# A change to a kernel

A Trainium2 kernel in raw Bass. Each change is traced through the code before it is run; then its result is given, and at the end why.

## The inputs

The reference program's inputs, by name, type and shape:

~~~text
x: float32 [16, 64, 512]
ctx_4096: float32 [16, 64, 512]
pos_BxS2: int32 [16, 64]
mask_BxSxS2_ik0: int32 [16, 64, 64]
L0_xattn_Wq: float32 [64, 64]
L0_xattn_bq: float32 [64]
L0_xattn_Wk: float32 [64, 64]
L0_xattn_bk: float32 [64]
L0_xattn_Wv: float32 [64, 64]
L0_xattn_bv: float32 [64]
L0_xattn_Wo: float32 [64, 64]
L0_xattn_bo: float32 [64]
L0_ffn_gate_w: float32 [512, 8]
L0_ffn_expert_w: float32 [8, 512, 512]
L1_ffn_gate_w: float32 [512, 8]
L1_ffn_up_w: float32 [512, 1024]
L1_ffn_down_w: float32 [1024, 512]
L1_ffn_fc1_w: float32 [512, 256]
L1_ffn_fc2_w: float32 [256, 512]
L1_ffn_expert_w: float32 [256, 256]
L1_ffn_ln_gamma: float32 [512]
L1_ffn_ln_beta: float32 [512]
L2_xattn_Wq: float32 [512, 4096]
L2_xattn_Wk: float32 [512, 1024]
L2_xattn_Wv: float32 [512, 1024]
L2_xattn_Wo: float32 [4096, 512]
L2_ffn_weight: float32 [512, 512]
L2_ffn_bias: float32 [512]
L2_ffn_centroids: float32 [64, 512]
L2_ffn_assignments: int32 [512]
L3_xattn_Wq: float32 [512, 512]
L3_xattn_bq: float32 [512]
L3_xattn_Wk: float32 [512, 512]
L3_xattn_bk: float32 [512]
L3_xattn_Wv: float32 [512, 512]
L3_xattn_bv: float32 [512]
L3_xattn_interference: float32 [16, 4, 4]
L3_xattn_amp: float32 [1]
L3_xattn_Wo: float32 [512, 512]
L3_xattn_bo: float32 [512]
L3_ffn_c1_w: float32 [16, 512]
L3_ffn_c2_w: float32 [1792, 16]
L3_ffn_w1: float32 [1792, 512]
L3_ffn_w2t: float32 [1792, 512]
~~~

## The kernel

This version passes the check below. Parts that the changes do not touch are left out, as marked.

~~~python
from contextlib import ExitStack
import numpy as np
import concourse.bass as bass
from concourse import mybir
F32 = mybir.dt.float32
F32R = mybir.dt.float32r
I32 = mybir.dt.int32
U32 = mybir.dt.uint32
ALU = mybir.AluOpType
ACT = mybir.ActivationFunctionType
AX = mybir.AxisListType.X
P = 128
B, S, D = 16, 64, 512
NT = B * S // P
# ... lines 15 to 35 left out
def constants():
    k = np.arange(P)
    parts = {
        "ident": np.eye(P),
# ... lines 40 to 63 left out
def lay_out(i):
# ... lines 65 to 73 left out
    a = {"x": chunked(x), "c": chunked(c), "ct": chunked(c.T), "const": constants()[0]}
# ... lines 75 to 108 left out
X, XT, CT, C, CONST = 0, 4096, 8192, 12288, 16384
CONST_AT = constants()[1]
NCONST = (max(b for _, b in CONST_AT.values()) + 7) // 8 * 8
SMALL = CONST + NCONST
# ... lines 113 to 125 left out
class Machine:
    def __init__(self, nc, ctx, dram, out):
        self.nc, self.ctx, self.dram, self.out = nc, ctx, dram, out
        self.at = (nc.sbuf_base + 31) // 32 * 32
        self.A = self.buf("arena", 0, R)
        self.plain, self.split, self.words = None, None, 0
        self.bank = ctx.enter_context(nc.psum_tensor("banks", [P, 8, 512], F32))
        self.spare, self.fresh = [], 156
        self.vector_self, self.vector_own = self.sem("vector_self"), 0
        self.half_set, self.var_done, self.rstd_done, self.xn_done = (
            self.sem(n) for n in ("half_set", "var_done", "rstd_done", "xn_done"))
        self.turned, self.xt_done = self.sem("turned"), self.sem("xt_done")
    def sem(self, name, total=None):
        if self.fresh:
            self.fresh -= 1
            s = Sem(self.ctx.enter_context(self.nc.semaphore(name)), 0, total)
        else:
            old = self.spare.pop(0)
            s = Sem(old.sem, old.base + old.total, total)
        if total:
            self.spare.append(s)
        return s
    def buf(self, name, at, words, dtype=F32):
        assert at + words <= WORDS and at % 8 == 0
        return self.nc.alloc_sbuf_tensor_at(name, [P, words], dtype, offset=self.at + 4 * at)
    def use(self, name, words, split=0):
        self.words = words
        self.plain = self.buf(name, R, words)
        self.split = self.buf(name + "_split", R + words, split, F32R) if split else None
    def f(self, at, n, *shape):
        if at < R:
            t = self.A[:, at:at + n]
        elif at < R + self.words:
            t = self.plain[:, at - R:at - R + n]
        else:
            return self.r(at, n, *shape).bitcast(F32)
        return shaped(t, shape)
    def r(self, at, n, *shape):
        at -= R + self.words
        assert at >= 0
        return shaped(self.split[:, at:at + n], shape)
    def const(self, name):
        lo, hi = CONST_AT[name]
        return self.A[:, CONST + lo:CONST + hi]
    def load(self, sp, to, src, sem, part=P):
        sp.dma_start(self.f(to, src.shape[-1])[0:part, :], src).then_inc(sem.sem, 16)
    def own(self, v, ins):
        ins.then_inc(self.vector_self.sem, 1)
        self.vector_own += 1
        v.wait_ge(*self.vector_self(self.vector_own))
    def moments(self, v, norm, t):
        f = self.f
        self.own(v, v.bn_stats(f(STAT + 6 * t, 6), f(X + t * D, D)))
        ins = v.bn_aggr(f(MEAN + 2 * t, 2), f(STAT + 6 * t, 6))
        if t % 4 == 3:
            self.own(v, ins)
            var = f(MEAN + 2 * (t - 3), 8, 4, 2)[:, :, 1]
            v.tensor_scalar(f(RSTD + t - 3, 4), var, EPS, None, ALU.add).then_inc(self.var_done.sem, 1)
    def rsqrt(self, g, norm):
        if norm == 0:
            g.wait_ge(*self.half_set(1))
        for h in range(2):
            self.rsqrt_half(g, norm, h)
    def rsqrt_half(self, g, norm, h):
        f = self.f
        g.wait_ge(*self.var_done(2 * norm + h + 1))
        g.tensor_tensor(f(RSTD + 4 * h, 4), f(RSTD + 4 * h, 4), f(HALVES, 4), ALU.pow).then_inc(self.rstd_done.sem, 1)
    def scale(self, v, norm, xn):
        f = self.f
        for t in range(NT):
            if t % 4 == 0:
                v.wait_ge(*self.rstd_done(2 * norm + t // 4 + 1))
            v.tensor_scalar(f(xn + t * D, D), f(X + t * D, D), f(MEAN + 2 * t, 1), f(RSTD + t, 1), ALU.subtract,
                            ALU.mult).then_inc(self.xn_done.sem, 1)
def mm(pe, dst, lhsT, rhs, k=0, n=1):
    return pe.matmul(dst, lhsT=lhsT, rhs=rhs, start=(k == 0), stop=(k == n - 1))
def mm3(pe, dst, lhsT, rhs, k, n):
# ... lines 203 to 208 stand in the diff
    return s
def spread(t, count, step, n):
    return bass.AP(t.tensor, t.offset, [list(t.ap[0]), [step, count], [1, n]])
def attn0(m):
    f, A, bank, dram = m.f, m.A, m.bank, m.dram
    m.use("window", 2 * NT * KW + (1 + WIN) * D, 2 * WIN * D)
    K0, V0 = R, R + NT * KW
    TOP, PROD = V0 + NT * KW, CT
    DOTS = TOP + D
    ATT = DOTS + WIN * D
    AV, SLOTS, SUM = DOTS, 8, PROD + 2048
    seltr = m.buf("selt_split", CT, NT * P, F32R)
    w0_in, const_in = m.sem("w0_in", 16), m.sem("const_in", 16)
    x_in, c_in = [m.sem(f"x_in{h}", 16) for h in range(2)], [m.sem(f"c_in{h}", 16) for h in range(2)]
    pads_set, proj_mm, proj_out = (m.sem(n, k) for n, k in (("pads_set", 5), ("proj_mm", 24), ("proj_out", 24)))
    prod_v, prod_g, dots_mm, dots_out, max_done = (
        m.sem(n, k) for n, k in (("prod_v", 48), ("prod_g", 48), ("dots_mm", 128), ("dots_out", 16), ("max", 16)))
    sub_done, exp_done, sum_mm, sum_done, att_done, hi_done, low_done = (
        m.sem(n, 4) for n in ("sub", "exp0", "sum_mm", "sum_done", "att", "att_hi", "att_low"))
    selt_done, wide_mm, av_done, pair_done, out_mm = (
        m.sem(n, k) for n, k in (("selt_done", 1), ("wide_mm", 64), ("av_done", 64), ("pair_done", 32), ("out0_mm", 32)))
    add_done = m.sem("add0_done", NT)
    ON_V, ON_G = ((0, 2), (4, 6), (7,)), (1, 3, 5)
    Q_BANK = {0: 0, 2: 1, 4: 2, 6: 3, 7: 4}
    TURN = (0, 2, 1, 4, 6, 3, 7, 5)
    PAIRS = ((0, 2), (1, 3), (4, 6), (5, 7))
    todo = ([("k", t) for t in range(NT)] + [("v", t) for t in range(4)] + [("q", t) for t in range(NT)]
            + [("v", t) for t in range(4, NT)])
    place, ring = {}, 0
    for what, t in todo:
        if what == "k" and t < 5:
            place[what, t] = t
        elif what == "q" and t in Q_BANK:
            place[what, t] = Q_BANK[t]
        else:
            place[what, t], ring = 5 + ring % 3, ring + 1
    cuts = [slice(c * P, (c + 1) * P) for c in range(4)]
    scale0 = HD0 ** -0.5
    bias0 = f(W0 + 4 * P, 4)
    dots = f(DOTS, WIN * D, WIN, D)
    hi, lo = m.r(ATT, WIN * D, WIN, D), m.r(ATT + WIN * D, WIN * D, WIN, D)
    def over_w(at, cut):
        return f(at, D)[:, cut].unsqueeze(1).broadcast_to([P, WIN, P])
    def sync(sp):
        m.load(sp, W0, dram["w0"], w0_in)
        for h in range(2):
            m.load(sp, C + h * 2048, dram["c"][:, h * 2048:(h + 1) * 2048], c_in[h])
        for h in range(2):
            m.load(sp, X + h * 2048, dram["x"][:, h * 2048:(h + 1) * 2048], x_in[h])
        m.load(sp, CONST, dram["const"], const_in)
    def tensor(pe):
        pe.wait_ge(*w0_in(16))
        for n, (what, t) in enumerate(todo):
            b = place[what, t]
            earlier = [i for i in range(n) if place[todo[i]] == b]
            if earlier:
                pe.wait_ge(*proj_out(earlier[-1] + 1))
            if what == "q":
                pe.wait_ge(*m.xn_done(t + 1))
            else:
                pe.wait_ge(*c_in[t // 4](16))
            mm(pe, bank[:, b, :], f(W0 + "qkv".index(what) * P, P),
               f((XT if what == "q" else C) + t * D, D)).then_inc(proj_mm.sem, 1)
        pe.wait_ge(*const_in(16))
        pe.wait_ge(*proj_out(24))
        at = CONST + CONST_AT["selw"][0] + P - 16
        begun = set()
        for w in range(WIN):
            if w >= 3:
                pe.wait_ge(*max_done(w - 2))
            for t in TURN:
                if t in ON_G:
                    pe.wait_ge(*prod_g(w * 3 + ON_G.index(t) + 1))
                else:
                    pe.wait_ge(*prod_v(w * 3 + [t in ts for ts in ON_V].index(True) + 1))
                sel = A[:, at - 16 * (t % 2):at - 16 * (t % 2) + 32]
                second = (w, t // 2) in begun
                begun.add((w, t // 2))
                pe.matmul(bank[t // 2 * 32:t // 2 * 32 + 32, 5 + w % 3, :], lhsT=sel, rhs=f(PROD + t * D, D),
                          start=not second, stop=second).then_inc(dots_mm.sem, 1)
        for c, cut in enumerate(cuts):
            pe.wait_ge(*exp_done(c + 1))
# ... lines 291 to 296 stand in the diff
            p = k // 8
            pe.wait_ge(*pair_done(k + 1))
            if k % 8 == 0 and p >= 2:
                pe.wait_ge(*add_done(2 * (p - 1)))
            for i in range(2):
                s = mm(pe, bank[:, 4 + p % 2 * 2 + i, :], f(W0 + 3 * P, P), f(AV + (2 * k % SLOTS * 2 + i) * D, D),
                       k % 8, 8)
            s.then_inc(out_mm.sem, 1)
        for n in range(4 * WIN):
            p, w = n // WIN, n % WIN
            if n >= 2:
                pe.wait_ge(*av_done(n - 1))
            for x, part in enumerate((hi, lo)):
                for i, t in enumerate(PAIRS[p]):
                    rows = slice(t // 2 * 32, t // 2 * 32 + 32)
                    s = pe.matmul(bank[:, n % 2 * 2 + i, :], lhsT=seltr[rows, t * P:(t + 1) * P], rhs=part[rows, w, :],
                                  start=x == 0, stop=x == 1)
            s.then_inc(wide_mm.sem, 1)
            if n % 2 and n >= 5:
                to_out((n - 5) // 2)
        to_out(30)
        to_out(31)
    def vector(v):
        def scale(t):
            if t % 4 == 0:
                v.wait_ge(*m.rstd_done(t // 4 + 1))
            v.tensor_scalar(f(XT + t * D, D), f(X + t * D, D), f(MEAN + 2 * t, 1), f(RSTD + t, 1), ALU.subtract,
                            ALU.mult).then_inc(m.xn_done.sem, 1)
        def top(w):
            v.wait_ge(*dots_out(w + 1))
            if w:
                v.wait_ge(*max_done(w))
            else:
                v.wait_ge(*pads_set(5))
            v.tensor_tensor(f(TOP, D), bank[:, 5 + w % 3, :], f(TOP, D), ALU.max).then_inc(max_done.sem, 1)
        v.wait_ge(*x_in[0](16))
        for t in range(4):
            m.moments(v, 0, t)
        v.wait_ge(*x_in[1](16))
        m.moments(v, 0, 4)
        for t in range(4):
            scale(t)
        for t in range(5, NT):
            m.moments(v, 0, t)
        for t in range(4, NT):
            scale(t)
        v.wait_ge(*pads_set(4))
        for w in range(WIN):
            for i, ts in enumerate(ON_V):
                t, n = ts[0], len(ts)
                if w == 0:
                    v.wait_ge(*proj_out(todo.index(("q", ts[-1])) + 1))
                else:
                    v.wait_ge(*dots_mm(NT * (w - 1) + TURN.index(ts[-1]) + 1))
                step = ts[-1] - t
                v.tensor_tensor(spread(f(PROD + t * D, D), n, step * D, D), bank[:, Q_BANK[t]:Q_BANK[t] + n, :],
                                spread(f(K0 + t * KW + w, D), n, step * KW, D), ALU.mult).then_inc(prod_v.sem, 1)
                if i == 1 and w:
                    top(w - 1)
        top(WIN - 1)
        v.wait_ge(*max_done(WIN))
        for cut in cuts:
            v.tensor_tensor(dots[:, :, cut], dots[:, :, cut], over_w(TOP, cut), ALU.subtract).then_inc(sub_done.sem, 1)
        def divide(c):
            v.wait_ge(*sum_mm(c + 1))
            v.reciprocal(f(SUM, D)[:, cuts[c]], bank[:, c, 0:P]).then_inc(sum_done.sem, 1)
            v.wait_ge(*sum_done(c + 1))
            v.tensor_tensor(dots[:, :, cuts[c]], dots[:, :, cuts[c]], over_w(SUM, cuts[c]), ALU.mult).then_inc(att_done.sem, 1)
        def low(c):
            v.wait_ge(*hi_done(c + 1))
            v.tensor_tensor(lo[:, :, cuts[c]], dots[:, :, cuts[c]], hi[:, :, cuts[c]].bitcast(F32),
                            ALU.subtract).then_inc(low_done.sem, 1)
# ... lines 369 to 416 left out
    def scalar(act):
# ... lines 418 to 430 left out
        act.activation(seltr[:, :], f(CONST + CONST_AT["selt"][0], NT * P), ACT.Copy).then_inc(selt_done.sem, 1)
# ... lines 432 to 443 left out
def gate_turn(m, pe, rows_done, turned, to):
    pe.wait_ge(*rows_done(2))
    for t in range(NT):
        s = pe.transpose(m.bank[:, 7, t * E0:(t + 1) * E0], m.f(to + t * P, P)[0:E0, :], m.const("ident")[0:E0, 0:E0])
    s.then_inc(turned.sem, 1)
def ffn0(m):
    f, r, A, bank, dram = m.f, m.r, m.A, m.bank, m.dram
# ... lines 451 to 507 left out
    def vector(v):
# ... lines 509 to 533 left out
        for j, weight in ((0, TMP + 8), (1, TMP)):
            m.own(v, v.tensor_tensor(pick[j], m.const("iota8").unsqueeze(2).broadcast_to([P, E0, NT]),
# ... lines 536 to 582 left out
def attn1(m):
    f, A, bank, dram = m.f, m.A, m.bank, m.dram
# ... lines 585 to 611 left out
    def tensor(pe):
        pe.wait_ge(*start)
        pe.wait_ge(*lat_in(16))
        for j in range(NL):
            for k in range(NL):
                s = mm(pe, bank[:, 6 + j, :], f(EXT + k * LAT1 + j * P, P), f(FC2 + k * D, D), k, NL)
# ... lines 618 to 625 left out
        for t in range(NT):
            if t >= 2:
                pe.wait_ge(*kv_done(t - 1))
            for c in range(DC):
                s = mm(pe, bank[:, 2 + t % 2, 0:P], f(KET + c * N + t * P, P), f(CT + c * N + t * P, P), c, DC)
            s.then_inc(kv_mm.sem, 1)
        for t in range(NT):
            at = CONST + CONST_AT["selw"][0] + P - 16 - 16 * (t % 2)
            pe.wait_ge(*xe_done(t + 1))
            s = mm(pe, bank[t // 2 * 32:t // 2 * 32 + 32, 4, :], A[:, at:at + 32], f(XN + t * D, D), t % 2, 2)
        s.then_inc(sums_mm.sem, 1)
        pe.wait_ge(*rsum_done(1))
        def widen(t):
            at = CONST + CONST_AT["selt"][0] + t * P
            if t >= 2:
                pe.wait_ge(*q_done(t - 1))
            mm(pe, bank[:, t % 2, :], A[:, at:at + P], f(KE, D)).then_inc(wide_mm.sem, 1)
        def mix(c, k):
            if k == 0 and c >= 2:
                pe.wait_ge(*mix_out(c - 1))
            s = mm(pe, bank[:, 5 - c % 2, :], f(FC1T + k * D + c * P, P), f(PROD1 + k * D, D), k, NL)
# ... lines 647 to 651 left out
        for t in range(NT):
# ... lines 653 to 657 left out
            mm(pe, bank[:, 6 + t % 2, :], f(KV + t * P, P), f(XN + t * D, D)).then_inc(o_mm.sem, 1)
            mix(t // NL, t % NL)
    def vector(v):
# ... lines 661 to 668 left out
        for t in range(NT):
            v.wait_ge(*kv_mm(t + 1))
            v.scalar_tensor_tensor(f(KV + t * P, P), bank[:, 2 + t % 2, 0:P], f(KSUM + t, 1), m.const("block8"),
# ... lines 672 to 738 left out
def ffn1(m):
    f, bank, dram = m.f, m.bank, m.dram
# ... lines 741 to 752 left out
    lat_mm, lat_out, down_mm = (m.sem(f"ffn1_{n}", NT) for n in ("lat_mm", "lat", "down_mm"))
# ... lines 754 to 762 left out
    def tensor(pe):
# ... lines 764 to 784 left out
        def latent(t):
            if t >= 4:
                pe.wait_ge(*lat_out(t - 3))
# ... lines 788 to 819 left out
    def vector(v):
# ... lines 821 to 853 left out
        def total(t):
            y = y_of(t)
            v.wait_ge(*lat_out(t + 1))
# ... lines 857 to 881 left out
        for t in range(4, NT):
            total(t)
            if t > 4:
                normal(t - 1)
            if t > 5:
                final(t - 2)
        normal(NT - 1)
        final(NT - 2)
        final(NT - 1)
    def scalar(act):
        act.wait_ge(*start)
        for t in range(NT):
            act.wait_ge(*m.turned(8 + t + 1))
            act.activation(xs[0][:, :, t * P:(t + 1) * P], bank[:, t % 4, :].rearrange("p (c n) -> p c n", c=DC),
                           ACT.Copy).then_inc(m.xt_done.sem, 1)
        gate_rows(m, act, gate_mm, 0, rows_done, ROWS)
        def relu(n):
            act.wait_ge(*up_mm(n + 1))
            if n >= 2:
                act.wait_ge(*h_lo(n - 1))
            act.activation(f(SQ[n % 2], HALF), bank[:, n % 4, :], ACT.Relu).then_inc(relu_out.sem, 1)
        def h_high(n):
            act.wait_ge(*sq_out(n + 1))
            if n == 0:
                act.wait_ge(*gate_turned(1))
            act.activation(hs[0][:, n % NU1, :], f(SQ[n % 2], HALF), ACT.Copy).then_inc(h_hi.sem, 1)
        def latent(t):
            act.wait_ge(*lat_mm(t + 1))
            act.wait_ge(*rw_done(1))
            if t == 3:
                act.wait_ge(*beta_done(NT))
            act.activation(y_of(t), bank[:, 4 + t % 4, :], ACT.Copy, scale=f(RW + t, 1)).then_inc(lat_out.sem, 1)
        for h in range(2):
            for n in range(h * NU1, (h + 1) * NU1):
                relu(n)
                if n % NU1:
                    h_high(n - 1)
            h_high((h + 1) * NU1 - 1)
            for t in range(4 * h, 4 * h + 4):
                latent(t)
    def pool(g):
        def h_low(n):
            g.wait_ge(*h_hi(n + 1))
            g.tensor_tensor(hs[1][:, n % NU1, :], f(SQ[n % 2], HALF), hs[0][:, n % NU1, :].bitcast(F32),
                            ALU.subtract).then_inc(h_lo.sem, 1)
        def beta(t):
            x = f(X + t * D, D)
            g.tensor_tensor(x, x, f(BETA, D), ALU.add).then_inc(beta_done.sem, 1)
        def rstd(t):
            g.wait_ge(*ln_var(2 * t + 2))
            g.tensor_tensor(f(RSTD + t, 1), f(RSTD + t, 1), f(HALVES, 1), ALU.pow).then_inc(ln_rstd.sem, 1)
        def gamma(t):
            y = y_of(t)
            g.wait_ge(*ln_y(t + 1))
            g.tensor_tensor(y, y, f(LN1, D), ALU.mult).then_inc(ln_g.sem, 1)
        g.wait_ge(*ln1_in(32))
        for n in range(NU1):
            h_low(n)
            g.wait_ge(*m.xn_done(16 + n + 1))
            beta(n)
        for t in range(4):
            rstd(t)
            if t:
                gamma(t - 1)
        gamma(3)
        for n in range(NU1, 2 * NU1):
            h_low(n)
        m.rsqrt_half(g, 4, 0)
        for t in range(4, NT):
            rstd(t)
            if t > 4:
# ... lines 953 to 958 stand in the diff
    uses = [("k", 0, h, 0) for h in range(2)] + [("q", 0, q, 0) for q in range(QH2)]
    for g in range(G2):
        nxt = g + 1 < G2
        uses += [("q", g, q, 1) for q in range(QH2)] + [("v", g, h, 0) for h in range(2)]
        uses += [("k", g + 1, 0, 0)] * nxt + [("a", g, 0, j) for j in range(4)]
        uses += [("q", g + 1, 0, 0)] * nxt + [("o", g, t, 0) for t in range(4)]
        uses += [("q", g + 1, 1, 0), ("q", g + 1, 2, 0)] * nxt + [("a", g, 1, j) for j in range(4)]
        uses += [("q", g + 1, 3, 0), ("k", g + 1, 1, 0)] * nxt + [("o", g, t, 1) for t in range(4)]
    return uses
def attn2(m):
    f, r, bank, dram, nc = m.f, m.r, m.bank, m.dram, m.nc
    STG_Q, STG_O, STG_KV = R, R + 2048, R + 4096
    QT, SC = XT, C + 2048
    PT, COS, SIN, MK, MNEG, VN = (R + 6144 + x for x in (0, 2048, 3072, 4096, 5120, 6144))
    KT = CONST + CONST_AT["selt"][0]
    POS, WRAP = PT, PT + 1024
    ROT, QC = C, C + 1024
    SPLIT = R + 13312
    m.use("grouped", 13312, 20480)
    XTS, WQS, WOS, ATS = SPLIT, SPLIT + 8192, SPLIT + 12288, SPLIT + 16384
    LQ, LA = DC * QH2 * D2, QH2 * HALF
    scale2 = D2 ** -0.5
    NB = 4
    uses = group_uses()
    at_use = {u: n for n, u in enumerate(uses)}
    turns = [u for u in uses if u[0] in "kq"]
    at_turn = {u: n for n, u in enumerate(turns)}
    by_vector = [u for u in uses if u[0] != "v"]
    at_vector = {u: n for n, u in enumerate(by_vector)}
    rope_in, pos_in, mask_in, q_in, kv_in, o_in = (m.sem(f"attn2_{n}_in") for n in ("rope", "pos", "mask", "q", "kv", "o"))
    xlo, pos_set, rope_mm, rope_out = (
        m.sem(f"attn2_{n}") for n in ("xlo", "onehot", "rope_mm", "rope_out"))
    use_mm, score_mm, turn_mm = m.sem("attn2_use_mm"), m.sem("attn2_score_mm"), m.sem("attn2_turn_mm")
    bank_v, bank_a = m.sem("attn2_bank_v"), m.sem("attn2_bank_a")
    rot_copied, rot_sin, rot_add = m.sem("attn2_rot"), m.sem("attn2_sin"), m.sem("attn2_rot_add")
    score_read, sub_done, exp_done, sum_done, att_done, turn_out = (
        m.sem(f"attn2_{n}") for n in ("score_read", "sub", "exp", "sum", "att", "turn_out"))
    at_hi, wq_hi, wq_lo, wq_lo0, wo_hi, wo_lo = (
        m.sem(f"attn2_{n}") for n in ("at_hi", "wq_hi", "wq_lo", "wq_lo0", "wo_hi", "wo_lo"))
    start = m.end
    xs = [r(XTS + x * DC * N, DC * N, DC, N) for x in (0, 1)]
    wqs = [r(WQS + x * LQ, LQ) for x in (0, 1)]
    wos = [r(WOS + x * LQ, LQ) for x in (0, 1)]
    ats = [r(ATS + x * LA, LA, QH2, HALF) for x in (0, 1)]
    def vector_has(e, u):
        e.wait_ge(*bank_v(at_vector[u] + 1))
    def group_load(sp, g, lo, hi, to, sem):
        sp.dma_start(f(to, hi - lo), dram["attn2"][g, :, lo:hi]).then_inc(sem.sem, 16)
    def sync(sp):
        sp.wait_ge(*start)
        m.load(sp, STG_KV, dram["rope"], rope_in)
        sp.dma_start(f(POS, N).bitcast(I32), dram["pos"]).then_inc(pos_in.sem, 16)
        sp.dma_start(f(MK, N).bitcast(I32), dram["mask"]).then_inc(mask_in.sem, 16)
        group_load(sp, 0, 0, 2048, STG_Q, q_in)
        sp.wait_ge(*rope_mm(4))
        group_load(sp, 0, 2048, 3072, STG_KV, kv_in)
        group_load(sp, 0, 3072, 5120, STG_O, o_in)
        sp.wait_ge(*wq_lo0(1))
        group_load(sp, 1, 0, 2048, STG_Q, q_in)
        for g in range(G2 - 1):
            sp.wait_ge(*use_mm(at_use["o", g - 1, 3, 1] + 1 if g else 6))
            group_load(sp, g + 1, 2048, 3072, STG_KV + (g + 1) % 2 * 1024, kv_in)
            sp.wait_ge(*wo_lo(g + 1))
            group_load(sp, g + 1, 3072, 5120, STG_O, o_in)
            if g + 2 < G2:
# ... lines 1024 to 1035 stand in the diff
            for h in range(2):
                for c in range(MAXPOS // P):
                    s = mm(pe, bank[:, 4 + 2 * j + h, :], f(STG_KV + c * 2 * D2 + j * D2, D2),
                           f(XT + c * N + h * HALF, HALF), c, MAXPOS // P)
                s.then_inc(rope_mm.sem, 1)
        pe.wait_ge(*rope_out(4))
        pe.wait_ge(*xlo(NT))
        def take(u):
            n = at_use[u]
            if n >= NB:
                old = uses[n - NB]
                if old[0] == "v":
                    pe.wait_ge(*bank_a(2 * old[1] + old[2] + 1))
                else:
                    vector_has(pe, old)
            return bank[:, n % NB, :]
        def k_rows(g, h):
            to = take(("k", g, h, 0))
            for c in range(DC):
                s = mm(pe, to, f(STG_KV + g % 2 * 1024 + c * D2, D2), f(CT + c * N + h * HALF, HALF), c, DC)
            s.then_inc(use_mm.sem, 1)
        def q_rows(g, q, h, between=None):
            to = take(("q", g, q, h))
            for c in range(DC):
                s = mm3(pe, to, [w[:, c * QH2 * D2 + q * D2:][:, 0:D2] for w in wqs],
                        [x[:, c, h * HALF:(h + 1) * HALF] for x in xs], c, DC)
                if c == DC - 1:
                    s.then_inc(use_mm.sem, 1)
                if between:
                    between(c)
        def v_rows(g, h):
            to = take(("v", g, h, 0))
            for t in range(4):
                for c in range(DC):
                    s = mm(pe, to[:, t * P:(t + 1) * P], f(CT + c * N + (4 * h + t) * P, P),
                           f(STG_KV + g % 2 * 1024 + DC * D2 + c * D2, D2), c, DC)
            s.then_inc(use_mm.sem, 1)
        def score(h, c):
            for bb, hp in [(bb, hp) for bb in range(8) for hp in range(2)][4 * c:4 * c + 4]:
                at = (bb // 2 * 4 + hp * 2 + bb % 2) * 64
                s = mm(pe, bank[:, 4 + at // 512, at % 512:at % 512 + 64],
                       f(QT + ((8 * h + bb) * QH2 + 2 * hp) * S, 2 * S), f(KT + (8 * h + bb) * S, S))
            if c == 3:
                s.then_inc(score_mm.sem, 1)
        def turn(g, h):
            for k in range(2):
                pe.wait_ge(*att_done(2 * g + h + 1))
                if 2 * g + h:
                    pe.wait_ge(*turn_out(2 * (2 * g + h - 1) + k + 1))
                for j in range(4):
                    s = pe.transpose(bank[:, 6 + k, j * P:(j + 1) * P], f(SC + h * 1024 + (4 * k + j) * P, P),
                                     m.const("ident"))
                s.then_inc(turn_mm.sem, 1)
        def apply(g, h):
            for k in range(2):
                pe.wait_ge(*bank_a(2 * g + h + 1))
                pe.wait_ge(*turn_out(2 * (2 * g + h) + k + 1))
                pair = [take(("a", g, h, 2 * k + b2)) for b2 in range(2)]
                for bp in (2 * k, 2 * k + 1):
                    for b2, to in enumerate(pair):
                        rows = slice(b2 * 64, b2 * 64 + 64)
                        s = mm(pe, to[:, (bp % 2) * 256:(bp % 2 + 1) * 256], f(VN + (4 * h + bp) * P, P)[rows, :],
                               f(PT + h * 1024 + bp * 256, 256)[rows, :])
                        if bp % 2:
                            s.then_inc(use_mm.sem, 1)
        def output(g, t, h):
            vector_has(pe, ("a", g, h, 1 if t < 2 else 3))
            to = take(("o", g, t, h))
            for q in range(QH2):
                s = mm3(pe, to, [x[:, q, t * P:(t + 1) * P] for x in ats], [w[:, q * D:(q + 1) * D] for w in wos], q, QH2)
            s.then_inc(use_mm.sem, 1)
        pe.wait_ge(*kv_in(16))
# ... lines 1108 to 1151 left out
    def vector(v):
# ... lines 1153 to 1167 left out
        for c in range(MAXPOS // P):
            v.tensor_scalar(f(XT + c * N, N), f(POS, N), m.const("posid")[:, c:c + 1], None,
# ... lines 1170 to 1308 left out
            if nxt:
                rotary(("k", g + 1, 0, 0))
            apply_high(g, 0)
            if nxt:
                rotary(("q", g + 1, 0, 0))
            exps(g, 1)
            if nxt:
                rotary(("q", g + 1, 1, 0))
            turn(g, 1)
            if nxt:
                rotary(("q", g + 1, 2, 0))
            act.wait_ge(*use_mm(at_use["o", g, 3, 0] + 1))
            apply_high(g, 1)
            if nxt:
                rotary(("q", g + 1, 3, 0))
                rotary(("k", g + 1, 1, 0))
    def pool(g_):
        def rotary(u):
            i, h = at_turn[u], u[2] if u[0] == "k" else u[3]
            rot = f(ROT + i % 2 * HALF, HALF)
            g_.wait_ge(*rot_copied(i + 1))
            g_.tensor_tensor(rot, rot, f(SIN + h * HALF, HALF), ALU.mult).then_inc(rot_sin.sem, 1)
        def divide(g, h):
            rows, tot = f(SC + h * 1024, 1024, 16, 64), f(SOFT + 32 * h + 16, 16)
            g_.wait_ge(*sum_done(2 * g + h + 1))
            g_.tensor_tensor(rows, rows, tot.unsqueeze(2).broadcast_to([P, 16, 64]), ALU.mult).then_inc(att_done.sem, 1)
        g_.wait_ge(*start)
        for u in uses[0:6]:
            rotary(u)
        for g in range(G2):
            nxt = g + 1 < G2
            rotary(("q", g, 0, 1))
            rotary(("q", g, 1, 1))
            divide(g, 0)
            rotary(("q", g, 2, 1))
            rotary(("q", g, 3, 1))
            if nxt:
                g_.wait_ge(*wq_hi(g + 2))
                g_.tensor_tensor(wqs[1], f(STG_Q, LQ), wqs[0].bitcast(F32), ALU.subtract).then_inc(wq_lo.sem, 1)
                rotary(("k", g + 1, 0, 0))
                rotary(("q", g + 1, 0, 0))
            divide(g, 1)
            if nxt:
                for q in range(1, QH2):
                    rotary(("q", g + 1, q, 0))
                rotary(("k", g + 1, 1, 0))
    m.end = bank_v(len(by_vector))
    return tensor, vector, scalar, pool, sync
W3, WO3, SM3 = R, R + 31744, R + 8192
C1S, C1H = W0, W0 + 384
def ffn2(m):
    f, bank, dram = m.f, m.bank, m.dram
    WT, CENT, XN = R + 12288, C + 2048, R + 19456
    DT, ASG, AHOT, RSEL, ONES, YD, QSEL = (R + 14336 + 512 * j for j in range(7))
    YS = (YD, QSEL + 256)
    m.use("dense", 33856)
    w_in, cent_in, asg_in = m.sem("ffn2_w_in"), m.sem("ffn2_cent_in"), m.sem("ffn2_assign_in")
    m.w3_in, m.wo3_in, m.sm3_in = m.sem("attn3_w_in"), m.sem("attn3_wo_in"), m.sem("attn3_small_in")
    ahot_done, dots_mm, sub_done, exp_done = (
        m.sem(f"ffn2_{n}") for n in ("ahot", "dots_mm", "sub", "exp"))
    hit_done, count_mm, csel_done, rsel_mm, rsel_done = (
        m.sem(f"ffn2_{n}") for n in ("hit", "count_mm", "csel", "rsel_mm", "rsel"))
    dense_mm, y_done, sel_done, x_done = (m.sem(f"ffn2_{n}") for n in ("dense_mm", "y", "sel", "x"))
    start = m.end
    m.ONES = ONES
    def sync(sp):
        sp.wait_ge(*start)
        m.load(sp, WT, dram["ffn2"][:, 0:DC * D], w_in)
        m.load(sp, CENT, dram["ffn2"][:, DC * D:], cent_in)
        m.load(sp, W3, dram["attn3"], m.w3_in)
        m.load(sp, WO3, dram["wo3"], m.wo3_in)
# ... lines 1380 to 1385 stand in the diff
            if t >= 4:
                pe.wait_ge(*m.xt_done(24 + t - 3))
            turn4(m, pe, t % 4, f(XN + t * D, D)).then_inc(m.turned.sem, 1)
        pe.wait_ge(*m.xt_done(24 + NT))
        pe.wait_ge(*cent_in(16))
        pe.wait_ge(*w_in(16))
        for t in range(NT):
            for c in range(DC):
                s = mm(pe, bank[:, 7, t * NCL:(t + 1) * NCL], f(XT + c * N + t * P, P), f(CENT + c * NCL, NCL), c, DC)
        s.then_inc(dots_mm.sem, 1)
        pe.wait_ge(*hit_done(1))
        for t in range(NT):
            s = mm(pe, bank[0:NCL, 6, 0:1], f(DT + t * NCL, NCL), f(ONES, 1), t, NT)
        s.then_inc(count_mm.sem, 1)
        pe.wait_ge(*csel_done(1))
        pe.wait_ge(*ahot_done(1))
        mm(pe, bank[:, 5, :], f(QSEL + 32, P)[0:NCL, :], f(AHOT, D)[0:NCL, :]).then_inc(rsel_mm.sem, 1)
        for t in range(NT):
            if t >= 4:
                pe.wait_ge(*y_done(t - 3))
            for c in range(DC):
                s = mm(pe, bank[:, t % 4, :], f(XT + c * N + t * P, P), f(WT + c * D, D), c, DC)
            s.then_inc(dense_mm.sem, 1)
    def vector(v):
        v.wait_ge(*start)
        for t in range(NT):
            m.moments(v, 5, t)
        m.scale(v, 5, XN)
        v.wait_ge(*asg_in(16))
        v.memset(f(ONES, P), 1.0)
        m.own(v, v.tensor_copy(f(ASG, D), f(ASG, D).bitcast(I32)))
        m.own(v, v.tensor_scalar(f(AHOT, D), f(ASG, D), 0.0, float(NCL), ALU.is_lt, ALU.mult))
        m.own(v, v.tensor_tensor(f(ASG, D), f(ASG, D), f(AHOT, D), ALU.add))
        m.own(v, v.tensor_scalar(f(ASG, D), f(ASG, D), 0.0, float(NCL - 1), ALU.max, ALU.min))
        v.tensor_scalar(f(AHOT, D), f(ASG, D), m.const("posid")[:, 0:1], None, ALU.is_equal).then_inc(ahot_done.sem, 1)
        dt, top8 = f(DT, 512, NT, NCL), f(QSEL, NT)
        wide8 = top8.unsqueeze(2).broadcast_to([P, NT, NCL])
        b7 = bank[:, 7, :].rearrange("p (t n) -> p t n", t=NT)
        v.wait_ge(*dots_mm(1))
        m.own(v, v.tensor_reduce(top8, b7, axis=AX, op=ALU.max))
        v.tensor_tensor(dt, b7, wide8, ALU.subtract).then_inc(sub_done.sem, 1)
        v.wait_ge(*exp_done(1))
        m.own(v, v.tensor_reduce(top8, dt, axis=AX, op=ALU.add))
        m.own(v, v.reciprocal(top8, top8))
        m.own(v, v.tensor_tensor(dt, dt, wide8, ALU.mult))
        v.tensor_scalar(dt, dt, 0.01, None, ALU.is_gt).then_inc(hit_done.sem, 1)
        v.wait_ge(*hit_done(1))
        m.own(v, v.tensor_reduce(top8, dt, axis=AX, op=ALU.max))
        v.wait_ge(*count_mm(1))
        m.own(v, v.tensor_scalar(f(QSEL + 16, 1)[0:NCL, :], bank[0:NCL, 6, 0:1], 0.0, None, ALU.is_gt))
        v.tensor_scalar(f(QSEL + 32, P)[0:NCL, :], f(ONES, P)[0:NCL, :], f(QSEL + 16, 1)[0:NCL, :], None,
                        ALU.mult).then_inc(csel_done.sem, 1)
        for t in range(NT):
            y, x = f(YS[t % 2], D), f(X + t * D, D)
            v.wait_ge(*dense_mm(t + 1))
            v.tensor_tensor(y, bank[:, t % 4, :], f(CENT + DC * NCL, D), ALU.add).then_inc(y_done.sem, 1)
            v.wait_ge(*sel_done(t + 1))
            v.scalar_tensor_tensor(x, y, f(QSEL + t, 1), x, ALU.mult, ALU.add).then_inc(x_done.sem, 1)
            v.wait_ge(*x_done(t + 1))
            m.moments(v, 6, t)
    def scalar(act):
        act.wait_ge(*start)
        for t in range(NT):
            act.wait_ge(*m.turned(24 + t + 1))
            act.activation(f(XT, DC * N, DC, N)[:, :, t * P:(t + 1) * P], bank[:, t % 4, :].rearrange(
                "p (c n) -> p c n", c=DC), ACT.Copy).then_inc(m.xt_done.sem, 1)
        act.wait_ge(*sub_done(1))
        act.activation(f(DT, 512), f(DT, 512), ACT.Exp, scale=10.0).then_inc(exp_done.sem, 1)
        act.wait_ge(*rsel_mm(1))
        act.activation(f(RSEL, D), bank[:, 5, :], ACT.Copy).then_inc(rsel_done.sem, 1)
    def pool(g):
        m.rsqrt(g, 5)
        g.wait_ge(*rsel_done(1))
        for t in range(NT):
            y = f(YS[t % 2], D)
            g.wait_ge(*y_done(t + 1))
            g.tensor_tensor(y, y, f(RSEL, D), ALU.mult).then_inc(sel_done.sem, 1)
            if t % 4 == 3:
                m.rsqrt_half(g, 6, t // 4)
    m.end = x_done(NT)
    return tensor, vector, scalar, pool, sync
def attn3(m):
    f, A, bank, dram = m.f, m.A, m.bank, m.dram
    FW, MIX, SI, BQK, BVB, BVS = R + 24576, R + 11296, R + 8736, R + 8760, R + 6144, R + 6656
    QT, KT, VN, OT, XN = R + 12288, R + 16384, C, R + 20480, R + 20480
    VX, PT, QX, PR, VD, W1 = R + 24576, R + 26624, R + 28672, CT, XT, R
    UN = 8
    NU = DC * UN
    scale3 = 8 ** -0.5
    m.w1_in, vd_in = m.sem("ffn3_w1_in"), m.sem("attn3_vd_in")
    mix_done, fold_mm, fold_out, bias_mm, bias_out = (
        m.sem(f"attn3_{n}") for n in ("mix", "fold_mm", "fold_out", "bias_mm", "bias_out"))
    row_mm, row_out, vn_mm, vn_out, bo_done = (
        m.sem(f"attn3_{n}") for n in ("row_mm", "row_out", "vn_mm", "vn_out", "bo"))
    qx_done, kx_done, vx_done, score_mm, score_read, exp_done = (
        m.sem(f"attn3_{n}") for n in ("qx", "kx", "vx", "score_mm", "score_read", "exp"))
    sum_done, att_done, turn_mm, turn_out, o_mm, kept = (
        m.sem(f"attn3_{n}") for n in ("sum", "att", "turn_mm", "turn_out", "o_mm", "kept"))
    m.c1_in = m.sem("ffn3_c1_in")
    start = m.end
    def sync(sp):
        m.load(sp, C1S, dram["c1"], m.c1_in)
        sp.wait_ge(*row_out(16))
        sp.wait_ge(*vn_out(NT))
        m.load(sp, W1, dram["w1"], m.w1_in)
        for T in range(DC):
            if T:
                sp.wait_ge(*vx_done(4 * T))
            for rep in range(2):
                for b2 in range(2):
                    dst = f(VD, 16 * P, NT, 2, P)[rep * S:(rep + 1) * S, :, b2, :]
# ... lines 1497 to 1502 stand in the diff
        for w in range(3):
            for c in range(DC):
                n = w * DC + c
                if n >= 4:
                    pe.wait_ge(*fold_out(n - 3))
                for T in range(DC):
                    s = mm(pe, bank[:, n % 4, T * P:(T + 1) * P], f(W3 + w * 2048 + T * D + c * P, P), f(MIX + T * P, P))
                s.then_inc(fold_mm.sem, 1)
        for j in range(8):
            mm(pe, bank[:, 6, j:j + 1], f(MIX + j % DC * P, P), f(SM3 + j, 1))
        for T in range(DC):
            s = mm(pe, bank[:, 7, T * P:(T + 1) * P], f(BVB + T * P, P), f(MIX + T * P, P))
        s.then_inc(bias_mm.sem, 1)
        pe.wait_ge(*bias_out(2))
        def feature_rows(w, src, first):
            for i in range(DC * 2):
                T, h, n = i // 2, i % 2, first + i
                free_bank(n)
                for c in range(DC):
                    s = mm(pe, bank[:, n % 8, :], f(FW + w * 2048 + c * D + T * P, P), f(src + c * N + h * HALF, HALF),
                           c, DC)
                s.then_inc(row_mm.sem, 1)
        def free_bank(n):
            if n >= 24:
                pe.wait_ge(*m.xt_done(32 + n - 23))
            elif n >= 16:
                pe.wait_ge(*vn_out(n - 15))
            elif n >= 8:
                pe.wait_ge(*row_out(n - 7))
        feature_rows(1, CT, 0)
        for t in range(NT):
            free_bank(8 + t)
            for c in range(DC):
                s = mm(pe, bank[:, t, :], f(CT + c * N + t * P, P), f(FW + 4096 + c * D, D), c, DC)
            s.then_inc(vn_mm.sem, 1)
        for t in range(NT):
            free_bank(16 + t)
            pe.wait_ge(*m.xn_done(40 + t + 1))
            turn4(m, pe, t, f(XN + t * D, D)).then_inc(m.turned.sem, 1)
        pe.wait_ge(*m.xt_done(32 + NT))
        feature_rows(0, XT, 24)
        pe.wait_ge(*row_out(16))
        def score(i):
            qx, kx = QX + i % 2 * 1024, QX + i % 2 * 1024 + 512
            pe.wait_ge(*qx_done(i + 1))
            pe.wait_ge(*kx_done(i + 1))
            if i >= 2:
                pe.wait_ge(*score_read(i - 1))
            for b2 in range(2):
                for mp in range(2):
                    to = bank[:, i % 2 * 2 + b2, :].rearrange("p (h m k) -> p h m k", h=4, m=2)[:, :, mp, :]
                    s = mm(pe, to, f(qx + (b2 * 4 + 2 * mp) * S, P), f(kx + b2 * 256, 256, 4, S))
            s.then_inc(score_mm.sem, 1)
        def turn(i):
            pe.wait_ge(*att_done(i + 1))
            if i:
                pe.wait_ge(*turn_out(2 * i))
            for k in range(2):
                for h in range(4):
                    s = pe.transpose(bank[:, 4 + k, h * P:(h + 1) * P], f(PR + i % 4 * 1024 + (k * 4 + h) * P, P),
                                     m.const("ident"))
                s.then_inc(turn_mm.sem, 1)
        def times_v(i):
            T, u = i // UN, i % UN
            pe.wait_ge(*turn_out(2 * i + 2))
            pe.wait_ge(*vx_done(4 * T + u // 2 + 1))
            if i >= 2:
                pe.wait_ge(*kept(i - 1))
            for b2 in range(2):
                for h in range(4):
                    s = mm(pe, bank[32 * h:32 * h + 32, 6 + i % 2, b2 * P:(b2 + 1) * P],
# ... lines 1574 to 1582 left out
    def vector(v):
        v.wait_ge(*m.sm3_in(16))
        m.own(v, v.tensor_scalar(f(SI, 16), f(SM3 + 12, 16), 0.1, f(SM3 + 28, 1), ALU.mult, ALU.mult))
        for T in range(DC):
            mix = f(MIX + T * P, P)
            m.own(v, v.tensor_tensor(mix.rearrange("p (a b) -> p a b", b=M3),
                                     m.const("block4").rearrange("p (a b) -> p a b", b=M3),
                                     f(SI + 4 * T, M3).unsqueeze(1).broadcast_to([P, P // M3, M3]), ALU.mult))
            v.tensor_tensor(mix, mix, m.const("ident"), ALU.add)
# ... lines 1592 to 1612 left out
        def keep(i):
# ... lines 1614 to 1616 left out
            odd = m.const("is_odd")
# ... lines 1618 to 1629 left out
    def scalar(act):
# ... lines 1631 to 1651 left out
        def prepare(i):
# ... lines 1653 to 1656 left out
            for k in range(M3):
                s = act.activation(f(QX + i % 2 * 1024, 512, 2, M3, S)[:, :, k, :], q, ACT.Copy,
                                   scale=m.const("is_m")[:, k:k + 1])
# ... lines 1660 to 1677 left out
    def pool(g):
# ... lines 1679 to 1683 left out
        def keys(i):
# ... lines 1685 to 1687 left out
            g.tensor_tensor(f(QX + i % 2 * 1024 + 512, 512, 2, 4, S),
                            f(KT + T * N + u * P, P, 2, S).unsqueeze(2).broadcast_to([P, 2, 4, S]),
                            m.const("is_h").unsqueeze(1).unsqueeze(3).broadcast_to([P, 2, 4, S]),
                            ALU.mult).then_inc(kx_done.sem, 1)
        def values(T, q):
# ... lines 1693 to 1695 left out
            g.tensor_tensor(f(VX + q * D, D).rearrange("p (f m) -> p f m", m=M3),
                            f(VD + q * D, D).rearrange("p (f m) -> p f m", m=M3),
                            m.const("m_half").unsqueeze(1).broadcast_to([P, P, M3]), ALU.mult).then_inc(vx_done.sem, 1)
# ... lines 1699 to 1718 left out
def ffn3(m):
    f, bank, dram = m.f, m.bank, m.dram
# ... lines 1721 to 1750 left out
    def tensor(pe):
        pe.wait_ge(*LAST)
        pe.wait_ge(*m.wo3_in(16))
        def project(t):
            if t >= 4:
                pe.wait_ge(*wo_add(t - 3))
            for c in range(DC):
                s = mm(pe, bank[:, t % 4, :], f(OT + c * N + t * P, P), f(WO3 + c * D, D), c, DC)
# ... lines 1759 to 1772 left out
        def inter(u):
# ... lines 1774 to 1776 left out
            mm(pe, bank[:, u % 2, 0:wd], low[0:96, t * P:(t + 1) * P], c2s[0:96, j * D:j * D + wd]).then_inc(inter_mm.sem, 1)
        def turn_h(w):
# ... lines 1779 to 1782 left out
            for k in range(wd // P):
                s = pe.transpose(bank[:, 4 + w % 2, k * P:(k + 1) * P], f(HS + w % 2 * D + k * P, P), m.const("ident"))
# ... lines 1785 to 1957 left out
    def pool(g):
# ... lines 1959 to 1975 left out
        for u in range(NU):
# ... lines 1977 to 1980 left out
            g.tensor_tensor(blocks, blocks, m.const("down32").unsqueeze(1).broadcast_to([P, nb, BLK]),
# ... lines 1982 to 1997 left out
def kernel(**inputs):
# ... lines 1999 to 2002 left out
    dram = {n: nc.dram_tensor(f"in_{n}", v.shape, mybir.dt.from_np(v.dtype), kind="ExternalInput").ap()
# ... lines 2004 to 2008 left out
~~~

## The check

Each version is built for the chip and then run in the instruction-level simulator with its race detector on. The run must end, and the outputs must be finite and agree with the reference within bounds. A version can fail by a data race, a semaphore race, a deadlock, NaN or inf, wrong values, a read of memory that it has not written, or a refusal by the build. The simulator fills memory that was never written with NaN and refuses most reads of bytes that still belong to an earlier tile.

## Change 1, to the kernel above

~~~diff
--- before.py
+++ after.py
@@ -203,6 +203,9 @@
     for x, (i, j) in enumerate(((0, 0), (0, 1), (1, 0))):
         s = pe.matmul(dst, lhsT=lhsT[i], rhs=rhs[j], start=(k == 0 and x == 0), stop=(k == n - 1 and x == 2))
     return s
+def stay_busy(m, pe, b, n):
+    for _ in range(n):
+        mm(pe, m.bank[:, b, 0:256], m.const("ident"), m.A[:, CONST:CONST + 256])
 def turn4(m, pe, b, src):
     for c in range(DC):
         s = pe.transpose(m.bank[:, b, c * P:(c + 1) * P], src[:, c * P:(c + 1) * P], m.const("ident"))
@@ -291,6 +294,7 @@
             for w in range(WIN):
                 s = mm(pe, bank[:, c, 0:P], m.const("ident"), dots[:, w, cut], w, WIN)
             s.then_inc(sum_mm.sem, 1)
+        stay_busy(m, pe, 7, 22)
         pe.wait_ge(*selt_done(1))
         pe.wait_ge(*low_done(4))
         def to_out(k):
@@ -953,6 +957,7 @@
                 gamma(t - 1)
         gamma(NT - 1)
         m.rsqrt_half(g, 4, 1)
+    m.rows_read = lat_out(NT)
     m.end = x_done(NT)
     return tensor, vector, scalar, pool, sync
 def group_uses():
@@ -1024,12 +1029,15 @@
                 sp.wait_ge(*wq_lo(g + 1))
                 group_load(sp, g + 2, 0, 2048, STG_Q, q_in)
     def tensor(pe):
+        pe.wait_ge(*m.rows_read)
+        stay_busy(m, pe, 7, 16)
         pe.wait_ge(*start)
         for t in range(NT):
             pe.wait_ge(*m.xn_done(24 + t + 1))
             if t >= 4:
                 pe.wait_ge(*xlo(t - 3))
             turn4(m, pe, t % 4, f(C + t * D, D)).then_inc(m.turned.sem, 1)
+        stay_busy(m, pe, 7, 18)
         pe.wait_ge(*pos_set(4))
         pe.wait_ge(*rope_in(16))
         for j in range(2):
@@ -1380,6 +1388,7 @@
         m.load(sp, SM3, dram["small3"], m.sm3_in)
         sp.dma_start(f(ASG, D).bitcast(I32), dram["assign"]).then_inc(asg_in.sem, 16)
     def tensor(pe):
+        stay_busy(m, pe, 6, 15)
         pe.wait_ge(*start)
         for t in range(NT):
             pe.wait_ge(*m.xn_done(32 + t + 1))
@@ -1497,6 +1506,7 @@
                     src = A[b2 * S:(b2 + 1) * S, VN:VN + NT * D].rearrange("p (t f) -> p t f", t=NT)
                     sp.dma_start(dst, src[:, :, T * P:(T + 1) * P]).then_inc(vd_in.sem, 16)
     def tensor(pe):
+        stay_busy(m, pe, 7, 18)
         pe.wait_ge(*start)
         pe.wait_ge(*mix_done(1))
         pe.wait_ge(*m.w3_in(16))
~~~

### Trace

1. The hunks.
   - A helper `stay_busy(m, pe, b, n)` issues n matmuls into `bank[:, b, 0:256]`, reading `ident` and arena words CONST to CONST+255. It increments nothing.
   - attn0: 22 matmuls on bank 7, after the `sum_mm` loop.
   - ffn1: `m.rows_read = lat_out(NT)`.
   - attn2: a wait on `m.rows_read`, then 16 on bank 7 before `start`, and 18 more on bank 7 after the turns.
   - ffn2: 15 on bank 6 before `start`.
   - attn3: 18 on bank 7 before `start`.

2. Operand legality. `ident` is [128,128] F32 and the moving operand is [128,256] F32, both in SBUF. The output is 256 fp32 words, 1 KiB, inside one 2 KiB bank. `mm` defaults to k=0, n=1, so `start` and `stop` are both true and nothing accumulates onto stale bits.

3. Are the 256 constant words written? `m.load(sp, CONST, dram["const"], const_in)` fills them, and attn0's PE waits `const_in(16)` before the dots. The array includes `selt`, 1024 words, so it covers 256. Every call comes later on the PE queue.

4. Could a writer touch those words? attn2 puts keys at `KT = CONST + CONST_AT["selt"][0]`. The layout of the parts is left out, so suppose `selt` overlaps words 128 to 255. Both attn2 calls precede the PE's `k_rows` matmuls, which any KT write depends on, and matmuls complete in program order. By ffn2's call all KT writes should precede the last `score`, which reads KT; that wait sits in left-out lines, but the score needs it anyway. No conflict follows from the printed lines.

5. attn0, bank 7. With WIN=16, dots use bank 5+w%3: w=0 is bank 5, w=8 is bank 7, w=14 is bank 7 and w=15 is bank 5. Is bank 7 still being read at the new call? `top(14)` waits `dots_out(15)`, so ScalarE has copied, then VectorE reads bank 7 and increments `max_done` to 15. VectorE waits `max_done(WIN)` before any `sub_done`. The PE has waited `exp_done(4)`; the exponentials consume the subtracted dots, though their wait on `sub_done` is left out. The bank is quiet.

6. After the 22 matmuls, `to_out` writes bank 7 first at k=8 (p=1, i=1) with `start` true. Both are TensorE writes over all 128 rows. The Trainium skill's PSUM page says matmul writes to PSUM land in issue order; its warning concerns different row tiles. The wide products between them use row slices but write banks 0 to 3 only.

7. ffn1 to attn2. `latent(t)` on ScalarE reads bank 4+t%4: t=0 bank 4, t=3 bank 7, t=7 bank 7, then increments `lat_out`. `lat_out(8)` therefore follows the last printed read of bank 7. ffn1's remaining printed VectorE work, `total`, `normal` and `final`, works through `y_of(t)`; part of its body is left out. ScalarE's loop ends at `latent(7)`.

8. Can the new wait hang or be met wrongly? ScalarE's `latent(7)` needs `lat_mm(8)`, issued by the PE in ffn1, ahead of the wait. `total(7)` waits `lat_out(8)` before the old `start` can be met, so it adds no cycle. Is the semaphore recycled? `sem` pops the oldest spare first, and a reused one keeps counting up from base+total. A later owner only adds past base+8, and increments of later stages depend on PE work after this wait. The attribute is set in ffn1's body, where `lat_out` is in scope.

9. attn2, bank 7 again. The turns use banks 0 to 3. The 18 matmuls precede the rope products, whose banks are 4+2j+h, reaching 7 at j=1, h=1. No other engine has a reason to read bank 7 until `rope_mm` is signalled.

10. ffn2, bank 6, before `start`. attn2 writes it in `turn` (6+k). The last `apply(G2-1, 1)` makes the PE wait `turn_out` for k=0 and k=1, the final counts. `score` uses 4+at//512 with at at most 960, so banks 4 and 5; uses take n%4. The rope reads were closed by `rope_out(4)`. Bank 6 is free, and the later count product restarts it with `start` at t=0.

11. attn3, bank 7, before `start`. ffn2's VectorE reads `b7` in the max and in the subtraction that increments `sub_done`. `hit_done` comes after `exp_done`, and the PE has waited `hit_done(1)`. Dense products use t%4 and the selection row bank 5. Bank 7 is next written by the bias products, on the same queue.

12. The helper signals nothing, so every `turned`, `use_mm` and `sum_mm` count is unchanged. The forecast is a pass. The riskiest new access is attn2's bank 7 write ahead of `start`, closed by `pe.wait_ge(*m.rows_read)`; the residue is ffn1's unprinted bank use.

Verdict before the run: it passes the check (chance of passing: 93 in 100).

### Result

The version passed the check. It also gave the right result on a Trainium2 chip.

## Why change 1 passed

A near version failed with a data race:

~~~text
PsumBankConflict: PSUM bank conflict (core 0): PE WRITE(banks) and the earlier Activation READ(banks) both use PSUM bank 4, partitions 0-31, and nothing orders them: the earlier instruction is Activation instruction #159 and engine PE is only synchronized with Activation instructions through #158.
Prior Instruction I-4165 : ACT Activation wait:S[ffn1_rw]>=1 out=[dt.float32@arena_49_set+12288:[[19120, 128], [1, 512]]] in=[dt.float32@banks_set+2048:[[4096, 128], [1, 512]], 0, dt.float32@arena_49_set+18388:[[19120, 128], [1, 1]], 0] func=ActivationFunctionType.Copy  update:S[ffn1_lat]++1
[cut]
~~~

From that version to this one:

~~~diff
--- before.py
+++ after.py
@@ -958,4 +958,5 @@
         gamma(NT - 1)
         m.rsqrt_half(g, 4, 1)
+    m.rows_read = lat_out(NT)
     m.end = x_done(NT)
     return tensor, vector, scalar, pool, sync
@@ -1029,5 +1030,6 @@
                 group_load(sp, g + 2, 0, 2048, STG_Q, q_in)
     def tensor(pe):
-        stay_busy(m, pe, 4, 16)
+        pe.wait_ge(*m.rows_read)
+        stay_busy(m, pe, 7, 16)
         pe.wait_ge(*start)
         for t in range(NT):
~~~

The easiest place to break is the run of filler matmuls at the top of attn2's `tensor`, which start before `pe.wait_ge(*start)`. In ffn1, ScalarE's `latent(t)` reads `bank[:, 4 + t % 4, :]`, so banks 4 to 7 are read last at t=4 to 7. The PE's own `pe.wait_ge(*lat_out(t - 3))` reaches only `lat_out(4)` at t=7, which covers t=0 to 3.

The near version wrote bank 4 with no wait. Its message names an Activation read of bank 4 that increments `ffn1_lat`, #159, with the PE synchronized only through #158. That is likely `latent(4)`, since `latent(0)` is covered by `lat_out(1)`.

Here `m.rows_read = lat_out(NT)` and `pe.wait_ge(*m.rows_read)` order all eight reads first. Moving to bank 7 alone would not help: `latent(7)` reads bank 7 and no printed PE wait covers it (not run). The rule, two engines on one bank and quadrant must be ordered, is in the message and on the Trainium skill's PSUM page. The wait adds no cycle, because all that `latent(7)` needs from the PE in the printed lines is matmuls issued earlier on its queue, and `start` follows `total(7)`, which already waits `lat_out(8)`.

The trace in hindsight. The forecast was right. Step 7 decided it, with step 8 for the cycle; the near version's message confirms that read as the hazard. Step 8 has a false reason: "increments of later stages depend on PE work after this wait". The `rope_in`, `pos_in` and `mask_in` loads wait only `sp.wait_ge(*start)`. A reused semaphore is still safe there, because `start` is `x_done(NT)`, reached after `total(7)` has waited `lat_out(8)`. Step 4 rested on a supposed `selt` offset, step 5 on the unprinted ScalarE wait before `exp_done`, and step 9 on "No other engine has a reason", with attn2's ScalarE body left out. The clean run settles these doubts for the checker, along with ffn1's unprinted bank use.

To carry over. When matmuls are placed ahead of a stage's start wait, list the previous stage's last reads of that PSUM bank by other engines, and check that a PE wait covers the final round, not just the rounds the ring reuse already waited for.
